# Reordering of the prologue: weight staging buffers, x transposes and the first four query projections across the tensor, scalar and vector engines

A Trainium2 kernel in raw Bass, reviewed for correctness before it was run.

## The reference

~~~python
import numpy as np
import jax
import jax.numpy as jnp
def _softmax(x, axis=-1):
    return jax.nn.softmax(x, axis=axis)
def _gelu(x):
    return jax.nn.gelu(x, approximate=True)
def _silu(x):
    return jax.nn.silu(x)
def _sigmoid(x):
    return jax.nn.sigmoid(x)
def _layernorm(x, axis=-1, eps=1e-05):
    m = jnp.mean(x, axis=axis, keepdims=True)
    v = jnp.var(x, axis=axis, keepdims=True)
    return (x - m) / jnp.sqrt(v + eps)
def _scatter_add(tgt, idx, src, axis=0):
    return tgt.at[idx].add(src)
def _segment_sum(src, seg, n):
    return jax.ops.segment_sum(src, seg, n)
kernel_name = 'mk_xattn_seq_d1_seqx_r4_1aaac0'
def setup_inputs(seed: int=0):
    np.random.seed(seed)
    _w = jnp.asarray
    def _rec_inputs():
        import jax
        import jax.numpy as jnp
        _rk = jax.random.key(seed)
        x = -0.000125 + 0.9999 * jax.random.normal(jax.random.fold_in(_rk, 1), (2, 512, 1024), jnp.float32)
        _lenS = 512 - jax.random.randint(jax.random.fold_in(_rk, 7), (2,), 0, max(1, 512 // 4) + 1, jnp.int32)
        _lenS2 = 1024 - jax.random.randint(jax.random.fold_in(_rk, 8), (2,), 0, max(1, 1024 // 4) + 1, jnp.int32)
        _ctx_4096P = jax.random.normal(jax.random.fold_in(_rk, 11), (2, 16, 1024), jnp.float32)
        _ctx_4096c = jax.random.dirichlet(jax.random.fold_in(_rk, 511), 0.3 * jnp.ones((16,), jnp.float32), (2, 1024))
        _ctx_4096t = jnp.einsum('bsk,bkd->bsd', _ctx_4096c, _ctx_4096P)
        _ctx_4096t = _ctx_4096t * jax.lax.rsqrt(jnp.mean(jnp.square(_ctx_4096t)) + 1e-12) * 0.953939
        ctx_4096 = 0.000227908 + 0.99994 * (_ctx_4096t + 0.3 * jax.random.normal(jax.random.fold_in(_rk, 611), (2, 1024, 1024), jnp.float32))
        _validS = jnp.arange(512)[None, :] < _lenS[:, None]
        _validS2 = jnp.arange(1024)[None, :] < _lenS2[:, None]
        _causal = jnp.tril(jnp.ones((512, 512), dtype=bool))
        mask_BxS2_bf1 = jnp.ones((2, 1024), dtype=bool)
        return (x, ctx_4096, mask_BxS2_bf1)
    x, ctx_4096, mask_BxS2_bf1 = _rec_inputs()
    def _L0_xattn_setup():
        import jax, jax.numpy as jnp
        import numpy as np
        HIDDEN = 1024
        HEADS = 32
        HEAD_DIM = HIDDEN // HEADS
        LN_EPS = 1e-05
        def _split_heads(x):
            B, S, _ = x.shape
            return x.reshape(B, S, HEADS, HEAD_DIM).transpose(0, 2, 1, 3)
        key = jax.random.key(seed)
        ks = jax.random.split(key, 7)
        B, S, SLOTS = (2, 1024, 128)
        hidden_states = jax.random.normal(ks[0], (B, S, HIDDEN), dtype=jnp.float32)
        memory_keys = jax.random.normal(ks[1], (B, SLOTS, HIDDEN), dtype=jnp.float32)
        memory_values = jax.random.normal(ks[2], (B, SLOTS, HIDDEN), dtype=jnp.float32)
        attention_mask = jnp.ones((B, SLOTS), dtype=jnp.bool_)
        Wq = jax.random.normal(ks[3], (HIDDEN, HIDDEN), dtype=jnp.float32) / np.sqrt(HIDDEN)
        Wout = jax.random.normal(ks[4], (HIDDEN, HIDDEN), dtype=jnp.float32) / np.sqrt(HIDDEN)
        ln_gamma = jnp.ones((HIDDEN,), dtype=jnp.float32)
        ln_beta = jnp.zeros((HIDDEN,), dtype=jnp.float32)
        return dict(hidden_states=hidden_states, memory_keys=memory_keys, memory_values=memory_values, attention_mask=attention_mask, Wq=Wq, Wout=Wout, ln_gamma=ln_gamma, ln_beta=ln_beta)
    _L0_xattn_all = _L0_xattn_setup()
    _L0_xattn_in = {k: v for k, v in _L0_xattn_all.items() if k in ('Wq', 'Wout', 'ln_gamma', 'ln_beta')}
    del _L0_xattn_all
    return {'x': x, 'ctx_4096': ctx_4096, 'mask_BxS2_bf1': mask_BxS2_bf1, 'L0_xattn_Wq': _L0_xattn_in['Wq'], 'L0_xattn_Wout': _L0_xattn_in['Wout'], 'L0_xattn_ln_gamma': _L0_xattn_in['ln_gamma'], 'L0_xattn_ln_beta': _L0_xattn_in['ln_beta']}
def reference(x, ctx_4096, mask_BxS2_bf1, L0_xattn_Wq, L0_xattn_Wout, L0_xattn_ln_gamma, L0_xattn_ln_beta):
    import jax
    import jax.numpy as jnp
    def _L0_xattn_ref(hidden_states, memory_keys, memory_values, attention_mask, Wq, Wout, ln_gamma, ln_beta):
        import jax, jax.numpy as jnp
        import numpy as np
        HIDDEN = 1024
        HEADS = 32
        HEAD_DIM = HIDDEN // HEADS
        LN_EPS = 1e-05
        def _split_heads(x):
            B, S, _ = x.shape
            return x.reshape(B, S, HEADS, HEAD_DIM).transpose(0, 2, 1, 3)
        residual = hidden_states
        mu = jnp.mean(hidden_states, axis=-1, keepdims=True)
        var = jnp.var(hidden_states, axis=-1, keepdims=True)
        x = (hidden_states - mu) * jax.lax.rsqrt(var + LN_EPS) * ln_gamma + ln_beta
        Q = _split_heads(x @ Wq.T)
        K = _split_heads(memory_keys)
        V = _split_heads(memory_values)
        scale = HEAD_DIM ** (-0.5)
        scores = jnp.einsum('bhsd,bhtd->bhst', Q, K) * scale
        mask = attention_mask[:, None, None, :]
        scores = jnp.where(mask, scores, -jnp.inf)
        probs = jax.nn.softmax(scores, axis=-1)
        attn = jnp.einsum('bhst,bhtd->bhsd', probs, V)
        B, _, S, _ = attn.shape
        attn = attn.transpose(0, 2, 1, 3).reshape(B, S, HIDDEN)
        out = attn @ Wout.T
        return residual + out
    x = _L0_xattn_ref(x, ctx_4096, ctx_4096, mask_BxS2_bf1, L0_xattn_Wq, L0_xattn_Wout, L0_xattn_ln_gamma, L0_xattn_ln_beta)
    return x
_drawn_inputs = setup_inputs
def setup_inputs(seed=0):
    import zlib
    import numpy as np
    out = dict(_drawn_inputs(seed))
    spreads = {'L0_xattn_ln_gamma': (1.0, 0.2), 'L0_xattn_ln_beta': (0.0, 0.364)}
    factors = {}
    for name, (base, spread) in spreads.items():
        noise = np.random.default_rng([zlib.crc32(name.encode()), seed]).standard_normal(out[name].shape)
        drawn = base * np.exp(spread * noise) if base else spread * noise
        out[name] = jnp.asarray(drawn.astype(out[name].dtype))
    for name, factor in factors.items():
        out[name] = (out[name] * factor).astype(out[name].dtype)
    return out
~~~

## The kernel before

This version passed the check below.

Parts that the change does not touch are left out, as marked.

~~~python
import numpy as np
import concourse.bass as bass
from concourse import mybir
F32 = mybir.dt.float32
F32R = mybir.dt.float32r
BF16 = mybir.dt.bfloat16
U8 = mybir.dt.uint8
ALU = mybir.AluOpType
ACT = mybir.ActivationFunctionType
BATCH, S, HID = 2, 512, 1024
T = 1024
HD = 32
P = 128
HPG = P // HD
GROUPS = HID // P
STEPS = GROUPS * BATCH
TOK = BATCH * S
TOK_TILES = TOK // P
KCH = HID // P
TT = T // P
ST = S // P
RING = 4
MASK = 3 * HD
BIAS = MASK + 1
ROWS = BIAS + 2
SCALE = float(HD) ** -0.5
EPS = 1e-5
BIG = 1.75 * 2.0 ** 127
POOL_TILES = (0, 1, 2, 4, 5, 6)
ADDS = len(POOL_TILES) - 1
SUM_SLOT = 1
FIRST_DIRECT = min(set(range(TT)) - set(POOL_TILES))
DVE_T = 32
STACKED = 2 * HPG * 16
M_ITEMS = HPG * ST
WOUT_BLOCKS = HID // P
SUMS_AT = (2, 5, 7)
LAST_SUMS_AT = (2, 3, 4)
PROJECTED = [0, 2, 1, 3] + list(range(4, STEPS))
def keys(a):
    return [("keys", a, 0)]
def maxima(a, *items):
    return [("max", a, i) for i in items]
def wout(o):
    return [("wout", 0, o)]
def bias(a):
    return [("bias", a, 0)]
FIRST_STEP = [
    ([], []),
    ([], maxima(1, 0, 1)),
    (maxima(1, 2), maxima(1, 3, 4)),
    (maxima(1, 5), keys(2) + maxima(1, 6)),
    (maxima(1, 7), maxima(1, 8, 9)),
    (maxima(1, 10), maxima(1, 11, 12)),
    (maxima(1, 13), maxima(1, 14, 15)),
    (maxima(2, 0), bias(1) + maxima(2, 1, 2, 3)),
]
STEP = [
    ([], keys(2)),
    (maxima(1, 4), maxima(1, 5, 6)),
# ... lines 61 to 69 left out
def items_of(n):
    items = [([i for i in with_01 if n + i[1] < STEPS], [i for i in with_23 if n + i[1] < STEPS])
             for with_01, with_23 in (FIRST_STEP if n == 0 else STEP)]
    if n == STEPS - 2:
        items[TT - 1] = (wout(0), wout(1))
    if n == STEPS - 1:
        items = [([], []) for _ in range(TT)]
        for o, tt in zip(range(2, WOUT_BLOCKS), (1, 2, 3, 5, 6, 7)):
# ... lines 78 to 83 left out
def with_group(g, first, count):
    return [("wq", g + 1)] + [("max", i) for i in range(first, first + count)]
WITH_GROUP = [with_group(0, 0, 0), with_group(1, 0, 2), with_group(2, 2, 4), with_group(3, 6, 3), with_group(4, 9, 3),
              with_group(5, 12, 3), with_group(6, 15, 1), [("bias", 0), ("keys", 1)]]
ORDER = [("wq", 0), ("keys", 0)] + [i for items in WITH_GROUP for i in items]
BUFFER = {item: at % 2 for at, item in enumerate(ORDER)}
FIRST_PARITY = len(ORDER) % 2
BEFORE = 3 + M_ITEMS
BEFORE_1 = BEFORE + vector_items(FIRST_STEP)
PER_STEP = vector_items(STEP)
STEP_PARITY = (FIRST_PARITY + len(flat(FIRST_STEP))) % 2
def vector_freed(n):
    return BEFORE_1 + PER_STEP * (n - 1)
VECTOR_FREED_LAST = vector_freed(STEPS - 2) + vector_items(items_of(STEPS - 2))
VECTOR_FREED_ALL = VECTOR_FREED_LAST + vector_items(items_of(STEPS - 1))
LAST_PARITY = (STEP_PARITY + len(flat(items_of(STEPS - 2)))) % 2
def build(nc, x, ctx, mask, wq, wout, gamma, beta, out):
    def sb(name, shape, dt):
        return nc.alloc_sbuf_tensor(name, shape, dt)
    ident = sb("ident", [P, P], F32)
    ones = sb("ones", [P, HD], F32)
    QA = sb("QA", [P, STEPS, S], F32)
    R = sb("R", [P, RING * HPG * (T + S)], F32R)
    KSZ, QSZ = HPG * T, HPG * S
    q_at = {2: RING * KSZ, 3: RING * KSZ + QSZ, 1: RING * KSZ + 2 * QSZ, 0: RING * KSZ + 3 * QSZ}
    KS = [R[:, r * KSZ:(r + 1) * KSZ].rearrange("p (h t) -> p h t", h=HPG) for r in range(RING)]
    QS = [R[:, q_at[r]:q_at[r] + QSZ].rearrange("p (h s) -> p h s", h=HPG) for r in range(RING)]
    XTh = [R[:, at:at + KCH * S].rearrange("p (k s) -> p k s", k=KCH) for at in (KSZ, 3 * KSZ)]
    XTl = [R[:, at:at + KCH * S].rearrange("p (k s) -> p k s", k=KCH) for at in (2 * KSZ, q_at[2])]
    KTh = sb("KTh", [P, T], F32R)
    KTl = sb("KTl", [P, T], F32R)
    WTh = [KTh[:, :], R[:, q_at[1]:q_at[1] + HID]]
    WTl = [KTl[:, :], R[:, q_at[1] + HID:q_at[1] + 2 * HID]]
    WOh = [R[:, at:at + GROUPS * S].rearrange("p (g n) -> p g n", n=S) for at in (0, 2 * KSZ)]
    WOl = [R[:, at:at + GROUPS * S].rearrange("p (g n) -> p g n", n=S) for at in (KSZ, q_at[1])]
    AH = [at.rearrange("p (g n) -> p g n", g=GROUPS) for at in (R[:, q_at[2]:q_at[2] + HID], KTh[:, :])]
    AL = [at.rearrange("p (g n) -> p g n", g=GROUPS) for at in (R[:, q_at[2] + HID:q_at[2] + 2 * HID], KTl[:, :])]
    C = [sb(f"C{r}", [P, TT, P], F32) for r in range(RING)]
    WR = [C[i][:, :, :].rearrange("p a c -> p (a c)") for i in range(2)]
    YT = [C[3][:, 4 * i:4 * i + 4, :].rearrange("p a c -> p (a c)") for i in range(2)]
    PR = sb("PR", [P, RING, HPG, S], F32)
    XS = PR[:, :, :, :].rearrange("p a b c -> p (a b c)").rearrange("p (t c) -> p t c", t=TOK_TILES)
    acc = sb("acc", [P, HPG, S], F32)
    WS = [acc[:, 2 * g:2 * g + 2, :].rearrange("p a b -> p (a b)") for g in range(2)]
    QT = sb("QT", [P, 2, S], F32R)
# ... lines 129 to 134 left out
    mx = sb("mx", [P, 2, (ST - 1) * HPG + P], F32)
    onesrow = QA[0:2, STEPS - 8:STEPS - 4, :]
    maskadd = QA[0:BATCH, STEPS - 4:STEPS - 2, :].rearrange("p n s -> p (n s)")
    maskrow = rsum[0:BATCH, 0:T // 4].bitcast(U8)
    SPARE = 100
    aux = sb("aux", [P, P], F32)
# ... lines 141 to 148 left out
    GAM, BET = 0, 32
    MX = [nc.alloc_psum_tensor(f"MX{i}", [P, T], F32) for i in range(2)]
    SX = [nc.alloc_psum_tensor(f"SX{i}", [P, S], F32) for i in range(2)]
    PV = nc.alloc_psum_tensor("PV", [P, S], F32)
    SM = nc.alloc_psum_tensor("SM", [P, S], F32)
    QP = [PV, SM]
# ... lines 155 to 187 left out
    FIRST_ROWS, LATER_ROWS = 16 * 5, 16 * 3
    LOOPS = STEPS // RING - 1
    APART = range(LOOPS * RING + 1, STEPS)
    with nc.Block() as block:
        @block.sync
        def _(sp):
# ... lines 194 to 233 left out
            def fixed_rows():
                sp.wait_ge(onesrow_ready, 1)
                sp.wait_ge(mask_ready, 1)
                for b, row in enumerate((MASK, SPARE)):
                    sp.dma_start(KS[0][row:row + 1, :, :].bitcast(F32),
                                 maskadd[b:b + 1, :].unsqueeze(1).to_broadcast([1, HPG, T])).then_inc(rows_in[0], 16)
                sp.dma_start(QS[0][MASK:BIAS, :, :].bitcast(F32), onesrow[0:1, :, :]).then_inc(rows_in[0], 16)
                for half in range(2):
                    hs = slice(2 * half, 2 * half + 2)
                    sp.dma_start(KS[0][BIAS:ROWS, hs, :].rearrange("p h t -> p (h t)").bitcast(F32),
                                 onesrow.rearrange("p n s -> p (n s)")).then_inc(rows_in[0], 16)
            def later_rows(r):
                row = (MASK, SPARE)[r % BATCH]
                sp.dma_start(KS[r][MASK:BIAS, :, :].bitcast(F32), KS[0][row:row + 1, :, :].bitcast(F32)).then_inc(rows_in[r], 16)
                sp.dma_start(KS[r][BIAS:ROWS, :, :].bitcast(F32), KS[0][BIAS:ROWS, :, :].bitcast(F32)).then_inc(rows_in[r], 16)
                sp.dma_start(QS[r][MASK:BIAS, :, :].bitcast(F32), QS[0][MASK:BIAS, :, :].bitcast(F32)).then_inc(rows_in[r], 16)
            def next_wq(par, g):
                sp.wait_ge(wt_ready, g + 1)
                load_wq(par, g + 2)
            keys_split(0)
# ... lines 254 to 262 left out
            bias_rows(0, 0)
            sp.wait_ge(q_done, BATCH * GROUPS - 1)
            keys_split(1)
            key_rows(1)
            queries_split(1)
            sp.wait_ge(q_done, BATCH * GROUPS)
            query_rows(1)
            sp.wait_ge(rows_in[0], FIRST_ROWS)
            for r in range(1, RING):
                later_rows(r)
# ... lines 273 to 286 left out
            for n in APART:
                if n == STEPS - 2:
                    for g in range(2):
                        sp.wait_ge(pv_done, n - 1 + g)
                        sp.dma_start(WR[g], wo_v[:, g, :]).then_inc(wo_in[g], 16)
                step(n, n % RING, (n + 3) // BATCH, n + 3 < STEPS, n + 2 < STEPS, n + 1 < STEPS)
            with sp.Fori(0, WOUT_BLOCKS // 2 - 1) as i:
                for g in range(2):
                    sp.wait_ge(wo_ready, 2 * i + g + 1)
                    sp.dma_start(WR[g], wo_v[:, bass.ds(2 * i + g + 2, 1), :].rearrange("p a c -> p (a c)")).then_inc(wo_in[g], 16)
            sp.wait_ge(sums_done, STEPS)
            for q in range(2):
                sp.dma_start(XS[:, q, :], xt_v[:, q, :]).then_inc(xr_in[q], 16)
# ... lines 300 to 315 left out
        def _(pool):
# ... lines 317 to 332 left out
            def add_probs(n, k):
                first, tt = POOL_TILES[0], POOL_TILES[k + 1]
                if k == 0:
                    if not is_first(n):
                        pool.wait_ge(sums_done, n)
                else:
                    pool.wait_ge(pool_used, ADDS * n + ADDS + k)
                pool.wait_ge(exp_done, 2 + TT * HPG * n + HPG * (tt + 1))
                a = PR[:, first % RING, :, :] if k == 0 else acc[:, :, :]
                nc.gpsimd.tensor_tensor(acc[:, :, :], a, PR[:, tt % RING, :, :], ALU.add).then_inc(pool_used, 1)
            def step(n, last=False):
# ... lines 344 to 353 left out
            for n in APART:
                step(n, n == STEPS - 1)
            normalise(STEPS - 1)
        @block.scalar
        def _(act):
            act.wait_ge(const_done, 1)
            act.dma_start(aux[GAM:GAM + KCH, :], gamma.rearrange("(k p) -> k p", p=P)).then_inc(aux_in, 16)
            act.dma_start(aux[BET:BET + KCH, :], beta.rearrange("(k p) -> k p", p=P)).then_inc(aux_in, 16)
            act.dma_start(maskrow, mask).then_inc(mask_in, 16)
            def deviations(b):
                act.wait_ge(var_ready, b + 1)
                ts = slice(b * ST, (b + 1) * ST)
                nc.scalar.activation(sd[:, ts], veps[:, ts], ACT.Sqrt).then_inc(sd_ready, 1)
            def normalised(t):
                act.wait_ge(norm_ready, t // ST + 1)
                nc.scalar.activation(XS[:, t, :], XS[:, t, :], ACT.Identity, scale=rstd[:, t:t + 1],
                                     bias=nmr[:, t:t + 1]).then_inc(xn_ready, 1)
            def scaled(i):
                k = i % KCH
                act.wait_ge(xt_ready, i + 1)
                if i >= 2:
                    act.wait_ge(xt_split, i - 1)
                nc.scalar.activation(YT[i % 2], SX[i % 2][:, :], ACT.Identity, scale=cols[:, GAM + k:GAM + k + 1],
                                     bias=cols[:, BET + k:BET + k + 1]).then_inc(y_ready, 1)
            def key_high(n, par):
                act.wait_ge(kt_ready, n + 1)
                if not is_first(n):
                    act.wait_ge(keys_in, STACKED * n)
                nc.scalar.activation(KTh[:, :], MX[par][:, :], ACT.Copy).then_inc(kt_hi, 1)
            deviations(0)
            for t in range(ST):
                normalised(t)
            key_high(0, BUFFER["keys", 0])
            act.wait_ge(cols_ready, 1)
            scaled(0)
            deviations(1)
            for i in range(1, KCH):
                scaled(i)
                if i % 2:
                    normalised(ST + i // 2)
            def wt_high(g):
                act.wait_ge(wt_ready, g + 1)
                nc.scalar.activation(WTh[g % 2], MX[BUFFER["wq", g]][:, :], ACT.Copy).then_inc(wt_hi, 1)
            def q_copy(n, step_of):
                act.wait_ge(q_done, n + 1)
                nc.scalar.activation(QA[:, step_of, :], QP[step_of % BATCH][:, :], ACT.Copy).then_inc(q_copied, 1)
            def bias_high(n, par):
                act.wait_ge(bt_ready, n + 1)
                if not is_first(n):
                    act.wait_ge(bias_in, 32 * n)
                nc.scalar.activation(BTh[:, :], MX[par][0:HPG, 0:S], ACT.Copy).then_inc(bt_hi, 1)
            act.sem_inc(q_copied, 2)
            act.wait_ge(rows_in[0], FIRST_ROWS)
            act.wait_ge(keys_in, STACKED)
            wt_high(0)
            scaled(KCH)
            scaled(KCH + 1)
            wt_high(1)
            for i in range(KCH + 2, 2 * KCH):
                scaled(i)
            for n, step_of in enumerate(PROJECTED[:2 * BATCH]):
                if n == 2 * BATCH - 1:
                    act.wait_ge(q_done, 2 * BATCH - 1)
                    wt_high(2)
                q_copy(n, step_of)
            for g in range(2, GROUPS):
                if g + 1 < GROUPS:
                    act.wait_ge(q_done, BATCH * g)
                    wt_high(g + 1)
                else:
                    bias_high(0, BUFFER["bias", 0])
                    act.wait_ge(q_done, BATCH * g)
                    nc.scalar.activation(warm[:, :], cols[:, 0:1], ACT.Exp)
                    key_high(1, BUFFER["keys", 1])
                for b in range(BATCH):
                    q_copy(BATCH * g + b, BATCH * g + b)
            def exps(n, u, tt, pair):
                for h in (2 * pair, 2 * pair + 1):
                    q = TT * HPG * n + HPG * tt + h
                    if h == 0:
                        act.wait_ge(tile_used, TT * n + tt + 1)
                        old, m = (tt - RING, n) if tt >= RING else (tt + RING, n - 1)
                        if old in POOL_TILES:
                            act.wait_ge(pool_used, ADDS * m + ADDS + max(POOL_TILES.index(old), 1))
                    act.wait_ge(scores_ready, q + 1)
                    nc.scalar.activation(PR[:, tt % RING, h, :], SX[h % 2][:, :], ACT.Exp, scale=SCALE).then_inc(exp_done, 1)
            act.sem_inc(exp_done, 2)
            def pv_copy(n):
                act.wait_ge(pv_done, n + 1)
                nc.scalar.activation(QA[:, bass.ds(n, 1), :].rearrange("p a s -> p (a s)"), PV[:, :], ACT.Copy).then_inc(pv_copied, 1)
            def high_and_bias(n, items, at):
                for kind, a, i in items:
# ... lines 446 to 459 left out
            step(0, 0, FIRST_STEP, FIRST_PARITY, first=True)
            with act.Fori(0, LOOPS) as j:
                for u in range(1, RING + 1):
                    step(RING * j + u, u, STEP, STEP_PARITY)
            for n in APART:
                step(n, n % RING, items_of(n), STEP_PARITY)
            pv_copy(STEPS - 1)
        @block.vector
        def _(dve):
            links = [0]
            def link(ins):
                links[0] += 1
                ins.then_inc(chain, 1)
                dve.wait_ge(chain, links[0])
            def statistics(b):
                ts = slice(b * ST, (b + 1) * ST)
                for t in range(b * ST, (b + 1) * ST):
                    dve.wait_ge(x_in[t], 16)
                    for half in range(2):
                        ins = nc.vector.bn_stats(stats[:, t, half, :], XS[:, t, half * S:(half + 1) * S])
                link(ins)
                for t in range(b * ST, (b + 1) * ST):
                    ins = nc.vector.bn_aggr(mv[:, t, :], stats[:, t, :, :].rearrange("p a b -> p (a b)"))
                link(ins)
                nc.vector.tensor_scalar(veps[:, ts], mv[:, ts, 1], EPS, None, ALU.add).then_inc(var_ready, 1)
            def norm_factors(b):
                ts = slice(b * ST, (b + 1) * ST)
                dve.wait_ge(sd_ready, b + 1)
                link(nc.vector.reciprocal(rstd[:, ts], sd[:, ts]))
                link(nc.vector.tensor_tensor(newt[:, ts], rstd[:, ts], rstd[:, ts], ALU.mult))
                link(nc.vector.tensor_tensor(newt[:, ts], newt[:, ts], veps[:, ts], ALU.mult))
                link(nc.vector.tensor_scalar(newt[:, ts], newt[:, ts], -0.5, 1.5, ALU.mult, ALU.add))
                link(nc.vector.tensor_tensor(rstd[:, ts], rstd[:, ts], newt[:, ts], ALU.mult))
                nc.vector.scalar_tensor_tensor(nmr[:, ts], mv[:, ts, 0], -1.0, rstd[:, ts], ALU.mult, ALU.mult).then_inc(norm_ready, 1)
            def split_x(i):
                b, k = divmod(i, KCH)
                dve.wait_ge(y_ready, i + 1)
                link(nc.vector.tensor_copy(XTh[b][:, k, :], YT[i % 2]))
                nc.vector.tensor_tensor(XTl[b][:, k, :], YT[i % 2], XTh[b][:, k, :].bitcast(F32), ALU.subtract).then_inc(xt_split, 1)
            def key_low(n, par):
                dve.wait_ge(kt_hi, n + 1)
                nc.vector.tensor_tensor(KTl[:, :], MX[par][:, :], KTh[:, :].bitcast(F32), ALU.subtract).then_inc(kt_lo, 1)
                dve.wait_ge(kt_lo, n + 1)
                dve.sem_inc(mx_freed, 1)
            def w_low(g):
                dve.wait_ge(wt_hi, g + 1)
                nc.vector.tensor_tensor(WTl[g % 2], MX[BUFFER["wq", g]][:, :], WTh[g % 2].bitcast(F32), ALU.subtract).then_inc(wt_lo, 1)
            statistics(0)
            norm_factors(0)
            dve.wait_ge(mask_in, 16)
            nc.vector.tensor_scalar(maskadd, maskrow, BIG, -BIG, ALU.mult, ALU.add).then_inc(mask_ready, 1)
            dve.wait_ge(aux_t, 1)
            nc.vector.tensor_copy(cols[:, :], SM[:, 0:P]).then_inc(cols_ready, 1)
            statistics(1)
            key_low(0, BUFFER["keys", 0])
            norm_factors(1)
            for i in range(KCH):
                split_x(i)
            w_low(0)
            split_x(KCH)
            split_x(KCH + 1)
            w_low(1)
            for i in range(KCH + 2, 2 * KCH):
                split_x(i)
            def split_queries(n):
                if not is_first(n):
                    dve.wait_ge(queries_in, STACKED * n)
                q = QA[:, bass.ds(n, 1), :].rearrange("p a s -> p (a s)")
                nc.vector.tensor_copy(QTh, q).then_inc(qt_hi, 1)
                dve.wait_ge(qt_hi, n + 1)
                nc.vector.tensor_tensor(QTl, q, QTh.bitcast(F32), ALU.subtract).then_inc(qt_lo, 1)
            def maximum(n, u, i, par):
                h, st = divmod(i, ST)
                c = st * HPG + h
                dve.wait_ge(m_ready, M_ITEMS * n + i + 1)
                nc.vector.tensor_reduce(mx[:, u % 2, c:c + 1], MX[par][:, :], mybir.AxisListType.X, ALU.max,
                                        negate=True).then_inc(mx_freed, 1)
            def bias_low(n, par):
                dve.wait_ge(bt_hi, n + 1)
                nc.vector.tensor_tensor(BTl[:, :], MX[par][0:HPG, 0:S], BTh[:, :].bitcast(F32), ALU.subtract).then_inc(bt_lo, 1)
                dve.wait_ge(bt_lo, n + 1)
                dve.sem_inc(mx_freed, 1)
            def invert_sums(n, part):
                if part == 0:
                    dve.wait_ge(sums_done, n + 1)
                    dve.wait_ge(attn_done, 1 + n)
                    nc.vector.transpose(rsum[:, :], SM[:, :]).then_inc(sums_turned, 1)
                if part == 1:
                    dve.wait_ge(sums_turned, n + 1)
                    nc.vector.reciprocal(rcol[:, :], rsum[:, :].rearrange("p (b i) -> p b i", i=DVE_T)[:, :, 0]).then_inc(recip_ready, 1)
                if part == 2:
                    dve.wait_ge(recip_ready, n + 1)
                    nc.vector.transpose(rsum[:, :].rearrange("p (b i) -> p b i", i=DVE_T),
                                        rcol[:, :].unsqueeze(2).to_broadcast([P, S // DVE_T, DVE_T])).then_inc(rsum_done, 1)
            dve.wait_ge(q_copied, 2 + 1)
            split_queries(0)
            for g in range(1, GROUPS):
                for item in WITH_GROUP[g]:
                    if item[0] == "wq":
                        w_low(item[1])
                    if item[0] == "max":
                        maximum(0, 0, item[1], BUFFER[item])
                if g == GROUPS - 4:
                    split_queries(1)
            bias_low(0, BUFFER["bias", 0])
            key_low(1, BUFFER["keys", 1])
            def wout_parts(o, par):
                half, n = divmod(o * P, S)
                src = MX[par][:, :].rearrange("p (g n) -> p g n", n=P)
                dve.wait_ge(wo_ready, o + 1)
                nc.vector.tensor_copy(WOh[half][:, :, n:n + P], src).then_inc(wo_hi, 1)
                dve.wait_ge(wo_hi, o + 1)
                nc.vector.tensor_tensor(WOl[half][:, :, n:n + P], src, WOh[half][:, :, n:n + P].bitcast(F32),
                                        ALU.subtract).then_inc(mx_freed, 1)
            def step(n, u, items, at, sums_at=SUMS_AT, first=False):
                for tt in range(TT):
# ... lines 576 to 594 left out
            for n in APART[:-1]:
                step(n, n % RING, items_of(n), STEP_PARITY)
            n = STEPS - 1
            step(n, n % RING, items_of(n), LAST_PARITY, LAST_SUMS_AT)
            def split_attn(t, q):
                src = QAt[:, :, bass.ds(t * P, P)]
                nc.vector.tensor_copy(AH[q][:, :, :], src).then_inc(ah_done, 1)
                dve.wait_ge(ah_done, t + 1)
                nc.vector.tensor_tensor(AL[q][:, :, :], src, AH[q][:, :, :].bitcast(F32), ALU.subtract).then_inc(al_done, 1)
            def add_residual(t, i, q, stored=True):
                dve.wait_ge(xr_in[q], 16 * (i + 1))
                if stored:
                    dve.wait_ge(out_in[q], 16 * i)
                for half in range(2):
                    dve.wait_ge(o_ready, 2 * t + half + 1)
                    cs = slice(half * S, (half + 1) * S)
                    nc.vector.tensor_tensor(XS[:, 2 + q, cs], XS[:, q, cs], MX[q][:, cs], ALU.add).then_inc(o_added, 1)
            dve.wait_ge(attn_done, STEPS)
            split_attn(0, 0)
            split_attn(1, 1)
            for part in range(3):
                invert_sums(STEPS - 1, part)
            for q in range(2):
                add_residual(q, 0, q, stored=False)
                split_attn(q + 2, q)
            dve.wait_ge(attn_done, 1 + STEPS)
            with dve.Fori(1, TOK_TILES // 2 - 1) as i:
                for q in range(2):
                    add_residual(2 * i + q, i, q)
                    split_attn(2 * i + q + 2, q)
            for q in range(2):
                add_residual(TOK_TILES - 2 + q, TOK_TILES // 2 - 1, q)
        @block.tensor
        def _(pe):
            pe.wait_ge(const_done, 5)
            def wt_transposes(g):
                pe.wait_ge(w_in[g % 2], 16 * (g // 2 + 1))
                for k in range(KCH):
                    ins = nc.tensor.transpose(MX[BUFFER["wq", g]][:, k * P:(k + 1) * P], WS[g % 2][:, k * P:(k + 1) * P], ident[:, :])
                ins.then_inc(wt_ready, 1)
            def keys_item(n, u, par, loads):
                pe.wait_ge(c_in[u % RING], 16 * loads)
                for t in range(TT):
                    ins = nc.tensor.transpose(MX[par][:, t * P:(t + 1) * P], C[u % RING][:, t, :], ident[:, :])
                ins.then_inc(kt_ready, 1)
            pe.wait_ge(aux_in, 32)
            nc.tensor.transpose(SM[:, 0:P], aux[:, :], ident[:, :]).then_inc(aux_t, 1)
            keys_item(0, 0, BUFFER["keys", 0], 1)
            def transpose_x(i):
                b, k = divmod(i, KCH)
                pe.wait_ge(xn_ready, (b + 1) * ST)
                if i >= 2:
                    pe.wait_ge(y_ready, i - 1)
                for t in range(ST):
                    ins = nc.tensor.transpose(SX[i % 2][:, t * P:(t + 1) * P], XS[:, b * ST + t, k * P:(k + 1) * P], ident[:, :])
                ins.then_inc(xt_ready, 1)
            def project(g, b, chunks=range(KCH)):
                ops = [(WTh, XTh), (WTl, XTh), (WTh, XTl)]
                for k in chunks:
                    for o, (w, v) in enumerate(ops):
                        ins = nc.tensor.matmul(QP[b][:, :], w[g % 2][:, k * P:(k + 1) * P], v[b][:, k, :],
                                               start=(k == 0 and o == 0), stop=(k == KCH - 1 and o == 2))
                if KCH - 1 in chunks:
                    ins.then_inc(q_done, 1)
            wt_transposes(0)
            for i in range(KCH + 2):
                transpose_x(i)
            pe.wait_ge(wt_lo, 1)
            wt_transposes(1)
            pe.wait_ge(xt_split, KCH)
            for k in range(KCH):
                if k >= 2:
                    transpose_x(KCH + k)
                project(0, 0, [k])
            pe.wait_ge(wt_lo, 2)
            pe.wait_ge(q_copied, 2 + 1)
            project(1, 0)
            pe.wait_ge(xt_split, BATCH * KCH)
            project(0, 1)
            def max_item(n, u, i, par):
                h, st = divmod(i, ST)
                if i == 0:
                    pe.wait_ge(keys_in, STACKED * (n + 1))
                    pe.wait_ge(queries_in, STACKED * (n + 1))
                for half in range(2):
                    cs = slice(half * S, (half + 1) * S)
                    ins = nc.tensor.matmul(MX[par][:, cs], QS[u % RING][0:BIAS, h, st * P:(st + 1) * P],
                                           KS[u % RING][0:BIAS, h, cs], start=True, stop=True)
                ins.then_inc(m_ready, 1)
            def bias_item(n, u, par):
                for st in range(ST):
                    ins = nc.tensor.transpose(MX[par][:, st * P:(st + 1) * P], mx[:, u % 2, st * HPG:st * HPG + P], ident[:, :])
                ins.then_inc(bt_ready, 1)
            def wout_item(o, par):
                pe.wait_ge(wo_in[o % 2], 16 * (o // 2 + 1))
                for k in range(KCH):
                    ins = nc.tensor.transpose(MX[par][:, k * P:(k + 1) * P], WR[o % 2][:, k * P:(k + 1) * P], ident[:, :])
                ins.then_inc(wo_ready, 1)
            def scores(n, u, tt, h):
                q = TT * HPG * n + HPG * tt + h
                if tt == 0 and h == 0:
                    pe.wait_ge(bias_in, 32 * (n + 1))
                pe.wait_ge(exp_done, q + 1)
                nc.tensor.matmul(SX[h % 2][:, :], KS[u % RING][0:ROWS, h, tt * P:(tt + 1) * P], QS[u % RING][0:ROWS, h, :],
                                 start=True, stop=True).then_inc(scores_ready, 1)
            def sum_probs(tile, start, stop):
                for h in range(HPG):
                    ins = nc.tensor.matmul(SM[h * HD:(h + 1) * HD, :], ones[:, :], tile(h), start=start, stop=stop,
                                           skip_group_check=True)
                return ins
            def values(n, u, tt):
                pe.wait_ge(exp_done, 2 + TT * HPG * n + HPG * (tt + 1))
                if tt == 0 and not is_first(n):
                    pe.wait_ge(pv_copied, n)
                for h in range(HPG):
                    ins = nc.tensor.matmul(PV[h * HD:(h + 1) * HD, :], C[u % RING][:, tt, h * HD:(h + 1) * HD],
                                           PR[:, tt % RING, h, :], start=(tt == 0), stop=(tt == TT - 1), skip_group_check=True)
                if tt == TT - 1:
                    ins.then_inc(pv_done, 1)
                if tt in POOL_TILES:
                    ins.then_inc(tile_used, 1)
            def direct_sum(n, tt):
                if tt not in POOL_TILES:
                    if tt == FIRST_DIRECT:
                        if not is_first(n):
                            pe.wait_ge(sums_turned, n)
                        ins = sum_probs(lambda h: PR[:, tt % RING, h, :], True, False)
                    else:
                        ins = sum_probs(lambda h: PR[:, tt % RING, h, :], False, False)
                    ins.then_inc(tile_used, 1)
            def last_sum(n):
                pe.wait_ge(pool_used, ADDS * n + 2 * ADDS)
                sum_probs(lambda h: acc[:, h, :], False, True).then_inc(sums_done, 1)
            def before_step_0(at):
                kind, i = ORDER[at]
                old, o = ORDER[at - 2]
                if old == "wq":
                    pe.wait_ge(wt_lo, o + 1)
                elif old == "keys":
                    pe.wait_ge(mx_freed, 1)
                elif old == "max":
                    pe.wait_ge(mx_freed, 1 + o + 1)
                if kind == "wq":
                    wt_transposes(i)
                elif kind == "max":
                    max_item(0, 0, i, at % 2)
                elif kind == "keys":
                    keys_item(i, i, at % 2, 1)
                else:
                    pe.wait_ge(mx_freed, 1 + M_ITEMS)
                    bias_item(0, 0, at % 2)
            at = 2 + len(WITH_GROUP[0])
            pe.wait_ge(rows_in[0], FIRST_ROWS)
            for g in range(1, GROUPS):
                end = at + len(WITH_GROUP[g])
                pe.wait_ge(wt_lo, g + 1)
                before_step_0(at)
                if g == GROUPS - 1:
                    at += 1
                    before_step_0(at)
                if g > 1:
                    pe.wait_ge(q_copied, 2 * g + 1)
                    project(g, 0)
                middle = (at + 1 + end + 1) // 2
                for i in range(at + 1, middle):
                    before_step_0(i)
                pe.wait_ge(q_copied, 2 * g + 2 if g > 1 else 2 * g + 3)
                project(g, 1)
                for i in range(middle, end):
                    before_step_0(i)
                at = end
            pe.sem_inc(tile_used, RING)
            def step(n, u, items, at, loads, freed, first=False):
                last_kind = None
                for tt in range(TT):
                    def mx_item(kind, a, i):
                        nonlocal at, freed, last_kind
                        pe.wait_ge(mx_freed, freed - (kind != "bias" or last_kind != ("max", M_ITEMS - 1)))
                        if kind == "keys":
                            keys_item(n + a, u + a, at % 2, loads)
                        elif kind == "bias":
                            bias_item(n + a, u + a, at % 2)
                        elif kind == "wout":
                            wout_item(i, at % 2)
                        else:
                            if first and i == 0:
                                pe.wait_ge(rows_in[a], LATER_ROWS)
                            max_item(n + a, u + a, i, at % 2)
                        at += 1
# ... lines 784 to 806 left out
            step(0, 0, FIRST_STEP, FIRST_PARITY, 1, BEFORE, first=True)
            pe.wait_ge(rows_in[RING - 1], LATER_ROWS)
            with pe.Fori(0, LOOPS) as j:
                for u in range(1, RING + 1):
                    n = RING * j + u
                    step(n, u, STEP, STEP_PARITY, j + 1 + (u + 2) // RING, vector_freed(n))
            for n in APART[:-1]:
                step(n, n % RING, items_of(n), STEP_PARITY, (n + 2) // RING + 1, vector_freed(n))
            n = STEPS - 1
            step(n, n % RING, items_of(n), LAST_PARITY, None, VECTOR_FREED_LAST)
            values(n, n % RING, TT - 1)
            direct_sum(n, TT - 1)
            def project_out(q, half):
                cs = slice(half * S, (half + 1) * S)
                ops = [(AH, WOh), (AL, WOh), (AH, WOl)]
                for g in range(GROUPS):
                    for o, (a, w) in enumerate(ops):
                        ins = nc.tensor.matmul(MX[q][:, cs], a[q][:, g, :], w[half][:, g, :],
                                               start=(g == 0 and o == 0), stop=(g == GROUPS - 1 and o == 2))
                ins.then_inc(o_ready, 1)
            pe.wait_ge(mx_freed, VECTOR_FREED_ALL - 1)
            pe.wait_ge(al_done, 1)
            project_out(0, 0)
            last_sum(STEPS - 1)
            pe.wait_ge(mx_freed, VECTOR_FREED_ALL)
            project_out(0, 1)
# ... lines 833 to 840 left out
_INS = ["x", "ctx_4096", "mask_BxS2_bf1", "L0_xattn_Wq", "L0_xattn_Wout", "L0_xattn_ln_gamma", "L0_xattn_ln_beta"]
def kernel(**inputs):
# ... lines 843 to 848 left out
    for name in _INS:
# ... lines 850 to 853 left out
        args.append(nc.dram_tensor(f"in_{name}", a.shape, _mybir.dt.from_np(a.dtype), kind="ExternalInput").ap())
    out = nc.dram_tensor("out_0", (BATCH, S, HID), F32, kind="ExternalOutput").ap()
# ... lines 856 to 859 left out
~~~

## The change

The change starts the query projection earlier. Group 0 of Wq moves into the staging pair inside `QS[1]` (`W_IN = [1, 0] + ...`), so it no longer waits for the first keys to leave `KTh`/`KTl`, and `project(0, 0)` runs chunk by chunk as each slice of x is transposed, scaled and split. The last six of the second batch's x transposes are spread between the chunks of `project(1, 0)`. Group 1 is then projected for batch 1 before group 0, so that `KTh`/`KTl` are free for group 2, and `PROJECTED` follows that order.

~~~diff
--- before.py
+++ after.py
@@ -23,8 +23,9 @@
 MASK = 3 * HD
 BIAS = MASK + 1
 ROWS = BIAS + 2
 SCALE = float(HD) ** -0.5
+W_IN = [1, 0] + [g % 2 for g in range(2, GROUPS)]
 EPS = 1e-5
 BIG = 1.75 * 2.0 ** 127
 POOL_TILES = (0, 1, 2, 4, 5, 6)
 ADDS = len(POOL_TILES) - 1
@@ -35,9 +36,9 @@
 M_ITEMS = HPG * ST
 WOUT_BLOCKS = HID // P
 SUMS_AT = (2, 5, 7)
 LAST_SUMS_AT = (2, 3, 4)
-PROJECTED = [0, 2, 1, 3] + list(range(4, STEPS))
+PROJECTED = [0, 2, 3, 1] + list(range(4, STEPS))
 def keys(a):
     return [("keys", a, 0)]
 def maxima(a, *items):
     return [("max", a, i) for i in items]
@@ -382,19 +383,20 @@
                 nc.scalar.activation(KTh[:, :], MX[par][:, :], ACT.Copy).then_inc(kt_hi, 1)
             deviations(0)
             for t in range(ST):
                 normalised(t)
+            def wt_high(g):
+                act.wait_ge(wt_ready, g + 1)
+                nc.scalar.activation(WTh[W_IN[g]], MX[BUFFER["wq", g]][:, :], ACT.Copy).then_inc(wt_hi, 1)
             key_high(0, BUFFER["keys", 0])
             act.wait_ge(cols_ready, 1)
             scaled(0)
+            wt_high(0)
             deviations(1)
             for i in range(1, KCH):
                 scaled(i)
                 if i % 2:
                     normalised(ST + i // 2)
-            def wt_high(g):
-                act.wait_ge(wt_ready, g + 1)
-                nc.scalar.activation(WTh[g % 2], MX[BUFFER["wq", g]][:, :], ACT.Copy).then_inc(wt_hi, 1)
             def q_copy(n, step_of):
                 act.wait_ge(q_done, n + 1)
                 nc.scalar.activation(QA[:, step_of, :], QP[step_of % BATCH][:, :], ACT.Copy).then_inc(q_copied, 1)
             def bias_high(n, par):
@@ -402,21 +404,18 @@
                 if not is_first(n):
                     act.wait_ge(bias_in, 32 * n)
                 nc.scalar.activation(BTh[:, :], MX[par][0:HPG, 0:S], ACT.Copy).then_inc(bt_hi, 1)
             act.sem_inc(q_copied, 2)
-            act.wait_ge(rows_in[0], FIRST_ROWS)
             act.wait_ge(keys_in, STACKED)
-            wt_high(0)
-            scaled(KCH)
-            scaled(KCH + 1)
             wt_high(1)
-            for i in range(KCH + 2, 2 * KCH):
+            for i in range(KCH, 2 * KCH):
                 scaled(i)
             for n, step_of in enumerate(PROJECTED[:2 * BATCH]):
                 if n == 2 * BATCH - 1:
                     act.wait_ge(q_done, 2 * BATCH - 1)
                     wt_high(2)
                 q_copy(n, step_of)
+            act.wait_ge(rows_in[0], FIRST_ROWS)
             for g in range(2, GROUPS):
                 if g + 1 < GROUPS:
                     act.wait_ge(q_done, BATCH * g)
                     wt_high(g + 1)
@@ -502,9 +501,9 @@
                 dve.wait_ge(kt_lo, n + 1)
                 dve.sem_inc(mx_freed, 1)
             def w_low(g):
                 dve.wait_ge(wt_hi, g + 1)
-                nc.vector.tensor_tensor(WTl[g % 2], MX[BUFFER["wq", g]][:, :], WTh[g % 2].bitcast(F32), ALU.subtract).then_inc(wt_lo, 1)
+                nc.vector.tensor_tensor(WTl[W_IN[g]], MX[BUFFER["wq", g]][:, :], WTh[W_IN[g]].bitcast(F32), ALU.subtract).then_inc(wt_lo, 1)
             statistics(0)
             norm_factors(0)
             dve.wait_ge(mask_in, 16)
             nc.vector.tensor_scalar(maskadd, maskrow, BIG, -BIG, ALU.mult, ALU.add).then_inc(mask_ready, 1)
@@ -512,15 +511,14 @@
             nc.vector.tensor_copy(cols[:, :], SM[:, 0:P]).then_inc(cols_ready, 1)
             statistics(1)
             key_low(0, BUFFER["keys", 0])
             norm_factors(1)
-            for i in range(KCH):
+            split_x(0)
+            w_low(0)
+            for i in range(1, KCH):
                 split_x(i)
-            w_low(0)
-            split_x(KCH)
-            split_x(KCH + 1)
             w_low(1)
-            for i in range(KCH + 2, 2 * KCH):
+            for i in range(KCH, 2 * KCH):
                 split_x(i)
             def split_queries(n):
                 if not is_first(n):
                     dve.wait_ge(queries_in, STACKED * n)
@@ -651,27 +649,34 @@
             def project(g, b, chunks=range(KCH)):
                 ops = [(WTh, XTh), (WTl, XTh), (WTh, XTl)]
                 for k in chunks:
                     for o, (w, v) in enumerate(ops):
-                        ins = nc.tensor.matmul(QP[b][:, :], w[g % 2][:, k * P:(k + 1) * P], v[b][:, k, :],
+                        ins = nc.tensor.matmul(QP[b][:, :], w[W_IN[g]][:, k * P:(k + 1) * P], v[b][:, k, :],
                                                start=(k == 0 and o == 0), stop=(k == KCH - 1 and o == 2))
                 if KCH - 1 in chunks:
                     ins.then_inc(q_done, 1)
             wt_transposes(0)
-            for i in range(KCH + 2):
-                transpose_x(i)
+            transpose_x(0)
+            transpose_x(1)
             pe.wait_ge(wt_lo, 1)
-            wt_transposes(1)
-            pe.wait_ge(xt_split, KCH)
             for k in range(KCH):
-                if k >= 2:
-                    transpose_x(KCH + k)
+                if k == KCH // 2:
+                    wt_transposes(1)
+                if k + 2 < KCH:
+                    transpose_x(k + 2)
+                pe.wait_ge(xt_split, k + 1)
                 project(0, 0, [k])
+                if k + 2 >= KCH:
+                    transpose_x(k + 2)
             pe.wait_ge(wt_lo, 2)
             pe.wait_ge(q_copied, 2 + 1)
-            project(1, 0)
-            pe.wait_ge(xt_split, BATCH * KCH)
-            project(0, 1)
+            for k in range(KCH):
+                if k + 2 < KCH:
+                    transpose_x(KCH + k + 2)
+                project(1, 0, [k])
+            for k in range(KCH):
+                pe.wait_ge(xt_split, KCH + k + 1)
+                project(1, 1, [k])
             def max_item(n, u, i, par):
                 h, st = divmod(i, ST)
                 if i == 0:
                     pe.wait_ge(keys_in, STACKED * (n + 1))
@@ -758,9 +763,9 @@
                 middle = (at + 1 + end + 1) // 2
                 for i in range(at + 1, middle):
                     before_step_0(i)
                 pe.wait_ge(q_copied, 2 * g + 2 if g > 1 else 2 * g + 3)
-                project(g, 1)
+                project(g if g > 1 else 0, 1)
                 for i in range(middle, end):
                     before_step_0(i)
                 at = end
             pe.sem_inc(tile_used, RING)
~~~

## The check

The check is the build for the chip, then a run in the instruction-level simulator with its race detector on. The run must end, and the outputs must be finite and agree with the reference within bounds. The ways it can end:

A. it passes
B. a data race: two accesses to the same memory (SBUF, PSUM or DRAM) that nothing orders, a PSUM bank conflict among them
C. a semaphore race: a wait that different increments can meet, or an increment or clear that is not ordered with a wait and can change what the wait sees
D. deadlock or hang: instructions wait on each other for ever, whether the build finds the cycle, the simulator stops, or the run times out
E. NaN or inf turns up in an output or on the way
F. wrong values: finite, but they differ from the reference by more than the check allows
G. a read of memory that was never written or still holds another tile's data, or an access out of bounds
H. the build refuses the kernel: no space, an operand or instruction that the hardware rules do not allow, or a check of the builder such as low-precision accumulation
I. the chip stops the program with an error

## The review, before the run

**Weight buffers.** `W_IN` is [1,0,0,1,0,1,0,1].
- Group 0 writes `QS[1]`. In the code shown, nothing but the weight groups of buffer 1 touches that region until the step 1 query rows, which come after `q_done` 16.
- Group 1 writes `KTh`/`KTl` after `act.wait_ge(keys_in, STACKED)`, and `w_low(1)` follows through `wt_hi`.
- Group 2 reuses buffer 0 after `q_done` 3, which is (0,0), (1,0), (1,1). Both readers of group 1 are done.
- Group 3 reuses buffer 1 after `q_done` 4, which now includes `project(0, 1)`. Safe.

**MX[0].** `wt_transposes(1)` at `k == KCH // 2` follows `pe.wait_ge(wt_lo, 1)`, so both readers of group 0 have finished. Safe.

**PV and SM.**
- `project(1, 0)` waits for `q_copied` 3, the copy of step 0 out of PV.
- `project(1, 1)` is the first projection into SM. It follows the vector engine's read for `cols`, which precedes every `split_x`.
- `project(0, 1)` waits for `q_copied` 5, the copy of step 3 out of SM.
- `PROJECTED = [0, 2, 3, 1]` matches the issue order. Interleaved transposes go to SX and MX banks, so they do not disturb PV's open accumulation.

**QA rows.** The `rows_in[0]` wait moved after the copies of steps 0, 2, 3 and 1. `onesrow` and `maskadd` lie in steps 8 to 13, so the wait still precedes their overwrite. `split_queries(1)` reads step 1 after `w_low(5)`, hence after that copy on the scalar queue. Safe.

**SX and YT.** `transpose_x(i)` waits for `y_ready` i-1 and `scaled(i)` waits for `xt_split` i-1. Both two-slot rotations hold.

**Progress, first half.** The tensor engine issues `transpose_x(0)` and `transpose_x(1)`, then waits for `wt_lo` 1. The scalar engine does `scaled(0)`, `wt_high(0)` and `deviations(1)`. The vector engine does `norm_factors(1)`, `split_x(0)` and `w_low(0)`. No cycle there.

In the loop over `project(0, 0, [k])`, slices 2 to 7 are transposed ahead of their chunks. Slices 8 and 9 follow chunks 6 and 7, once `normalised(7)` has brought `xn_ready` to 8. The loop ends with `xt_ready` = 10 and `q_done` = 1.

**Progress, second half: the place that deserves the least trust.** The tensor engine next executes `pe.wait_ge(wt_lo, 2)`, which is met, and then `pe.wait_ge(q_copied, 2 + 1)`. Only after that does it issue `transpose_x(KCH + k + 2)`, slices 10 to 15, inside the `project(1, 0, [k])` loop.

The scalar engine runs `act.sem_inc(q_copied, 2)`, `wt_high(1)`, then `for i in range(KCH, 2 * KCH): scaled(i)`, and only then the first `q_copy`. `scaled(8)` and `scaled(9)` complete. `scaled(10)` waits for `xt_ready` 11, which only `transpose_x(10)` can supply.

So the tensor engine needs `q_copied` 3 before slice 10, while the scalar engine needs slices 10 to 15 before it raises `q_copied` from 2 to 3. In the code shown, only that `sem_inc` and `q_copy` increment `q_copied`. The vector engine cannot break the cycle: it sits in `split_x(10)` waiting for `y_ready` 11.

The final state is `xt_ready` = `y_ready` = `xt_split` = 10, `q_done` = 1, `q_copied` = 2, `wt_lo` = 2.

In the earlier version slices 10 to 15 were transposed inside the `project(0, 0, [k])` loop, ahead of the `q_copied` wait, so the same scalar order was harmless.

**Other failures first?** Up to this point every shown access is ordered. No shape, dtype or operand changes beyond the buffer index, and `W_IN` is defined after `GROUPS`. Numerics are unchanged: the same three-term split product in the same chunk order.

A 1%, B 2%, C 1%, D 94%, E 0.5%, F 0.5%, G 0.5%, H 0.5%, I 0%.

Forecast: D

## The result

The version deadlocked.

~~~text
DeadlockException: Deadlock detected!
simulate(): machine quiescent with 18 timeline(s) still parked — deadlock:
  core 0 I-2112: parked on SemWait { wait: SyncWait { sync_type: semaphore, id: 125, ant_name: Some("y_ready"), wait_mode: sem_ge_imm, wait_value: Some(11), wait_reg: None }, receive_overhead_ns: 7 }
  core 0 I-2114: parked on DeviceAcquire { device: Engine { engine: DVE, component: WAIT_STAGE }, role: OTHER, parts: DeviceParts { mask: 65535, mode: 0 } }
  core 0 I-2116: parked on DeviceAcquire { device: Engine { engine: DVE, component: WAIT_STAGE }, role: OTHER, parts: DeviceParts { mask: 65535, mode: 0 } }
  core 0 I-2118: parked on DeviceAcquire { device: Engine { engine: DVE, component: WAIT_STAGE }, role: OTHER, parts: DeviceParts { mask: 65535, mode: 0 } }
  core 0 I-2120: parked on DeviceAcquire { device: Engine { engine: DVE, component: WAIT_STAGE }, role: OTHER, parts: DeviceParts { mask: 65535, mode: 0 } }
  core 0 I-2122: parked on DeviceAcquire { device: Engine { engine: DVE, component: WAIT_STAGE }, role: OTHER, parts: DeviceParts { mask: 65535, mode: 0 } }
  core 0 I-2124: parked on DeviceAcquire { device: Engine { engine: DVE, component: WAIT_STAGE }, role: OTHER, parts: DeviceParts { mask: 65535, mode: 0 } }
  core 0 I-2126: parked on DeviceAcquire { device: Engine { engine: DVE, component: WAIT_STAGE }, role: OTHER, parts: DeviceParts { mask: 65535, mode: 0 } }
  core 0 I-2128: parked on DeviceAcquire { device: Engine { engine: DVE, component: WAIT_STAGE }, role: OTHER, parts: DeviceParts { mask: 65535, mode: 0 } }
  core 0 I-2136: parked on DeviceAcquire { device: Engine { engine: DVE, component: ISSUE_QUEUE }, role: OTHER, parts: DeviceParts { mask: 65535, mode: 0 } }
  core 0 I-3003: parked on SemWait { wait: SyncWait { sync_type: semaphore, id: 133, ant_name: Some("q_copied"), wait_mode: sem_ge_imm, wait_value: Some(3), wait_reg: None }, receive_overhead_ns: 12 }
  core 0 I-454: parked on SemWait { wait: SyncWait { sync_type: semaphore, id: 154, ant_name: Some("exp_done"), wait_mode: sem_ge_imm, wait_value: Some(10), wait_reg: None }, receive_overhead_ns: 35 }
  core 0 I-456: parked on DeviceAcquire { device: Engine { engine: Pool, component: WAIT_STAGE }, role: OTHER, parts: DeviceParts { mask: 65535, mode: 0 } }
  core 0 I-797: parked on SemWait { wait: SyncWait { sync_type: semaphore, id: 124, ant_name: Some("xt_ready"), wait_mode: sem_ge_imm, wait_value: Some(11), wait_reg: None }, receive_overhead_ns: 4 }
  core 0 I-87: parked on SemWait { wait: Sy
~~~

## The repair

A later version passed the same check. Against the failing version:

~~~diff
--- before.py
+++ after.py
@@ -401,25 +401,28 @@
                 nc.scalar.activation(QA[:, step_of, :], QP[step_of % BATCH][:, :], ACT.Copy).then_inc(q_copied, 1)
             def bias_high(n, par):
                 act.wait_ge(bt_ready, n + 1)
                 if not is_first(n):
                     act.wait_ge(bias_in, 32 * n)
                 nc.scalar.activation(BTh[:, :], MX[par][0:HPG, 0:S], ACT.Copy).then_inc(bt_hi, 1)
             act.sem_inc(q_copied, 2)
             act.wait_ge(keys_in, STACKED)
             wt_high(1)
-            for i in range(KCH, 2 * KCH):
+            scaled(KCH)
+            scaled(KCH + 1)
+            q_copy(0, PROJECTED[0])
+            for i in range(KCH + 2, 2 * KCH):
                 scaled(i)
-            for n, step_of in enumerate(PROJECTED[:2 * BATCH]):
+            for n in range(1, 2 * BATCH):
                 if n == 2 * BATCH - 1:
                     act.wait_ge(q_done, 2 * BATCH - 1)
                     wt_high(2)
-                q_copy(n, step_of)
+                q_copy(n, PROJECTED[n])
             act.wait_ge(rows_in[0], FIRST_ROWS)
             for g in range(2, GROUPS):
                 if g + 1 < GROUPS:
                     act.wait_ge(q_done, BATCH * g)
                     wt_high(g + 1)
                 else:
                     bias_high(0, BUFFER["bias", 0])
                     act.wait_ge(q_done, BATCH * g)
                     nc.scalar.activation(warm[:, :], cols[:, 0:1], ACT.Exp)
~~~

## Which parts matter

Each of these was run through the same check:

- only the part of the repair at lines 416 to 416 (from `q_copy(n, step_of)`) of the failing version: deadlocked, as before

## Why

**The lines.** The change moved the last x transposes on the tensor engine behind a wait. It left the scalar engine's copy out of PV behind the work on those same transposes.

**Tensor engine, in code order.**
- The loop over `project(0, 0, [k])` issues slices 2 to 9 with `transpose_x(k + 2)`. Slices 0 and 1 come before the loop, so ten slices are done and `xt_ready` counts 10. The last chunk raises `q_done` to 1.
- Next come `pe.wait_ge(wt_lo, 2)` and `pe.wait_ge(q_copied, 2 + 1)`.
- Only after these does `transpose_x(KCH + k + 2)` issue slices 10 to 15.

**Scalar engine, in code order.**
- `act.sem_inc(q_copied, 2)` sets the count to 2, then `wt_high(1)` runs.
- `for i in range(KCH, 2 * KCH):` runs `scaled(8)` to `scaled(15)`.
- Only then does the first `q_copy` run, which raises `q_copied` to 3.

**The cycle.** `scaled(8)` and `scaled(9)` use slices that exist. `scaled(10)` executes `act.wait_ge(xt_ready, i + 1)`, a wait for 11. The increment to 11 comes from `transpose_x(10)`, which stands after the `q_copied` wait in the tensor stream. The increment of `q_copied` to 3 stands after `scaled(10)` in the scalar stream. Neither engine can move. The earlier version issued slices 10 to 15 inside the `project(0, 0, [k])` loop, ahead of that wait, so the same scalar order was harmless.

**The message.**
- The wait on `xt_ready` with value 11 is `scaled(10)`.
- The wait on `q_copied` with value 3 is the tensor engine's. The vector engine also has a wait for 3, before `split_queries(0)`, but it comes later in a stream that is stopped at `split_x(10)`.
- The wait on `y_ready` with value 11 is `split_x(10)`, since `dve.wait_ge(y_ready, i + 1)` gives 11. The other vector entries queue behind it.
- The wait on `exp_done` with value 10 fits the first `add_probs`: 2 + 4·(1 + 1) = 10. It is a victim, as the exponentials come much later in the scalar stream.

**The repair.** The scalar engine now runs `scaled(KCH)`, `scaled(KCH + 1)`, `q_copy(0, PROJECTED[0])`, then `scaled` from `KCH + 2`. `q_copy(0, ...)` waits for `q_done` 1. That needs x slices 0 to 7 split and, in the tensor engine's order, slice 8 transposed. `scaled(KCH + 1)`, ahead of the copy, also needs slice 9, and `transpose_x(9)` asks for `y_ready` 8 and `xn_ready` 8. Nothing in that chain needs slice 10. So `q_copied` reaches 3, the tensor engine passes its wait, and slices 10 to 15 follow. The cycle is removed, not hidden: PV is still copied before `project(1, 0)` overwrites it. The later version passed.

The part that cures is the early `q_copy` before `scaled(10)`. The loop's new start at 1 goes with it and keeps copy 0 from being made twice. `q_copy(n, PROJECTED[n])` in place of `q_copy(n, step_of)` names the same steps; applied alone it deadlocked as before.

Keeping `scaled(8)` and `scaled(9)` ahead of the copy does not look necessary for progress, because `q_done` 1 does not depend on them (not run).

**Not settled.** The message is cut off at I-87, and it reports 18 parked timelines of which 15 appear. It prints no semaphore values; the counts of 10 and 2 are from the code. The early copy and the new loop start were not run separately.

## On a chip

It would hang on a chip too: the two waits stand in separate in-order instruction streams, each ahead of the increment the other needs, so no timing can satisfy them. This rests on the code and on the Trainium skill's page on debugging hangs, which gives unsatisfiable semaphore waits as a usual cause of a kernel hang; no chip run is shown.

## The review in hindsight

The review was right. The deciding step was to lay the tensor and scalar streams side by side and ask what stands before each increment: "the tensor engine needs `q_copied` 3 before slice 10, while the scalar engine needs slices 10 to 15 before it raises `q_copied` from 2 to 3". Counting the slices issued by the end of the new `project(0, 0, [k])` loop as ten gave the two wait values of 11, and the message then printed these and the `q_copied` wait for 3.

It also compared with the earlier order, where slices 10 to 15 preceded the wait. That showed why the scalar order of `scaled` before `q_copy`, which the change kept, became faulty. Its finding that the vector engine stops at `split_x(10)` matches the `y_ready` entry. The buffer and bank checks it closed as safe agree with the pass of the later version, which keeps those parts.

## What to carry to other kernels

When work on one engine is moved past a wait, list the increments that now come after the wait, and find which other engine must consume them before it can satisfy that wait. Check each stream in code order with real counts, including streams whose order barely changed. A copy that frees a PSUM accumulator should stand in its engine's stream before any wait on work that the producer issues only after the accumulator is free.
